# A change to a kernel

A Trainium2 kernel in raw Bass. Each change is traced through the code before it is run; then its result is given, and at the end why.

## The inputs

From the reference program:

~~~python
kernel_name = 'mk_seq_postln_d1_jaxref_r4_8a79c0'
~~~

The reference program's inputs, by name, type and shape:

~~~text
L0_attn_hidden_states: float32 [8, 1024, 256]
L0_attn_w_in: float32 [1024, 256]
L0_attn_w_conv: float32 [512, 1, 4]
L0_attn_w_xproj: float32 [96, 512]
L0_attn_w_dt: float32 [512, 64]
L0_attn_b_dt: float32 [512]
L0_attn_A_log: float32 [512, 16]
L0_attn_D: float32 [512]
L0_attn_w_out: float32 [256, 512]
L0_ffn_W_qkv: float32 [256, 768]
L0_ffn_b_qkv: float32 [768]
L0_ffn_W_gate: float32 [256, 8]
L0_ffn_b_gate: float32 [8]
L0_ffn_W_experts: float32 [8, 256, 256]
L0_ffn_b_experts: float32 [8, 256]
~~~

## The kernel

This version passes the check below. Parts that the changes do not touch are left out, as marked.

~~~python
from contextlib import ExitStack
import concourse.bass as bass
from concourse import mybir
F32 = mybir.dt.float32
BF16 = mybir.dt.bfloat16
F32R = mybir.dt.float32r
ALU = mybir.AluOpType
ACT = mybir.ActivationFunctionType
AX = mybir.AxisListType
P = 128
NB = 8
T = 1024
TT = T // P
H = 256
KH = H // P
DIN = 512
M = DIN // P
NS = 16
R = 64
KC = 4
PAD = KC - 1
HALF = 512
HEADS = 16
HD = H // HEADS
E = 8
QR = 6 * HD
# ... lines 27 to 29 left out
VC = 32
# ... lines 31 to 33 left out
def layer_norm_stats(dve, stats, ln, chain, value):
    mean_e, mean_o, dev_e, dev_o = (stats[:, :, i] for i in (1, 4, 2, 5))
    dve.tensor_tensor(ln[:, 0, :], mean_e, mean_o, ALU.add).then_inc(chain, 1)
    dve.tensor_tensor(ln[:, 2, :], mean_e, mean_o, ALU.subtract).then_inc(chain, 1)
    dve.tensor_tensor(ln[:, 1, :], dev_e, dev_o, ALU.add).then_inc(chain, 1)
    dve.wait_ge(chain, value(3))
    dve.scalar_tensor_tensor(out=ln[:, 2, :], in0=ln[:, 2, :], scalar=0.25, in1=ln[:, 2, :],
                             op0=ALU.mult, op1=ALU.mult).then_inc(chain, 1)
    dve.tensor_scalar(ln[:, 0, :], ln[:, 0, :], 0.5, None, ALU.mult).then_inc(chain, 1)
    dve.wait_ge(chain, value(4))
    return dve.scalar_tensor_tensor(out=ln[:, 1, :], in0=ln[:, 1, :], scalar=1.0 / H, in1=ln[:, 2, :],
                                    op0=ALU.mult, op1=ALU.add)
def mamba_phase(nc, d):
    with ExitStack() as ctx:
        def sb(name, shape, dt=F32):
            return ctx.enter_context(nc.sbuf_tensor(name, shape, dt))
        def sem(name):
            return ctx.enter_context(nc.semaphore(name))
        ps = ctx.enter_context(nc.psum_tensor("ps1", [P, 8, HALF], F32))
        def pair(i):
            return ps[:, 2 * i:2 * i + 2, :].rearrange("p a b -> p (a b)")
# ... lines 55 to 57 left out
        w_out = sb("w_out", [P, M, H])
# ... lines 59 to 67 left out
        x_nat = sb("x_nat", [P, TT, H])
# ... lines 69 to 131 left out
        s_ve = sem("mean_var_done")
# ... lines 133 to 170 left out
        def _(pool):
            pool.sem_inc(s_zc, 4)
# ... lines 173 to 176 left out
            for m in range(M):
                pool.tensor_scalar(d_diag[:, m, :], ident[:, :], d_col[:, m:m + 1], None, ALU.mult).then_inc(s_const, 1)
            pool.wait_ge(s_a, 1)
            pool.tensor_scalar(a_col[:, :, :], a_col[:, :, :], -1.0, None, ALU.mult).then_inc(s_const, 1)
            pool.wait_ge(s_const, CONSTS)
            def conv_pool(b):
# ... lines 183 to 185 left out
                for j in range(KC):
                    tap = sp_x[:, j % 2, :] if j else conv[m]
                    weight = w_conv[:, m, j:j + 1].broadcast_to([P, T])
                    mult = pool.tensor_tensor(tap, h_raw[:, m, j:j + T], weight, ALU.mult)
                    if j:
                        mult.then_inc(s_cvp, 1)
                        pool.wait_ge(s_cvp, at + (2 * j - 1))
                        pool.tensor_tensor(conv[m], conv[m], tap, ALU.add).then_inc(s_cvp if j < KC - 1 else s_cvpd, 1)
                        if j < KC - 1:
                            pool.wait_ge(s_cvp, at + 2 * j)
            def softplus_pool(b):
# ... lines 197 to 199 left out
                pool.tensor_tensor(sp_d[m], sp_e[m], ones, ALU.add).then_inc(s_spp, 1)
# ... lines 201 to 206 left out
                pool.tensor_tensor(sp_d[m], sp_l[m], sp_d[m], ALU.add).then_inc(s_spp, 1)
                pool.wait_ge(s_spp, b * 4 + 4)
                pool.wait_ge(s_relu, b * M + (m + 1))
                pool.tensor_tensor(delta[:, m, :], delta[:, m, :], sp_d[m], ALU.add).then_inc(s_dlp, 1)
            with pool.Fori(0, NB) as b:
                conv_pool(b)
                softplus_pool(b)
                for m in range(M):
# ... lines 215 to 218 left out
                    pool.tensor_tensor(u[:, m, :], delta[:, m, :], hs[:, m, :], ALU.mult).then_inc(s_u, 1)
                for mp in range(M // 2):
                    with pool.Fori(0, NS // 2) as n2:
                        for k in range(2):
                            i = b * UNITS + n2 * 2 + (mp * NS + k)
                            for mi in range(2):
# ... lines 225 to 227 left out
                                pool.tensor_tensor(zC[:, mi, :], z[:, mi, :], c_rows[:, k, :], ALU.mult).then_inc(s_zc, 1)
        @block.tensor
        def _(pe):
            pe.sem_inc(s_y, 2)
# ... lines 232 to 234 left out
            def rows(i, n):
                pe.wait_ge(s_dbx, i * 2 + 2)
                for half in range(2):
                    mm = pe.matmul(ps[:, 4 + half, :], sel_of(n), bc_parts[:, half * HALF:(half + 1) * HALF],
                                   start=True, stop=True)
                mm.then_inc(s_b, 1)
                pe.wait_ge(s_cs, i + 1)
                for half in range(2):
                    mm = pe.matmul(ps[:, 6 + half, :], sel_of(n + NS), bc_parts[:, half * HALF:(half + 1) * HALF],
                                   start=True, stop=True)
                mm.then_inc(s_c, 1)
            def add(i, mi, last=False):
                pe.wait_ge(s_zc, i * 2 + (mi + 5))
                for half in range(2):
                    mm = pe.matmul(ps[:, 2 * mi + half, :], ident[:, :], zC[:, mi, half * HALF:(half + 1) * HALF],
                                   start=False, stop=last, skip_group_check=True)
                mm.then_inc(s_y, 1)
            def in_proj(m, to):
                for half in range(2):
                    for k in range(KH):
                        mm = pe.matmul(ps[:, 2 * to + half, :], w_in[:, k, m * P:(m + 1) * P],
                                       xT[:, k, half * HALF:(half + 1) * HALF], start=(k == 0), stop=(k == KH - 1))
                mm.then_inc(s_in, 1)
            def out_proj(b):
                for t in range(TT):
                    for m in range(M):
                        mm = pe.matmul(ps[:, (6 if t < 4 else 4) + t % 4 // 2, (t % 2) * H:(t % 2 + 1) * H],
                                       yg[:, m, t * P:(t + 1) * P], w_out[:, m, :], start=(m == 0), stop=(m == M - 1))
                    if t % 4 == 3:
                        mm.then_inc(s_o, 1)
            def batch(b, first):
# ... lines 266 to 279 left out
                for j, m in enumerate(CONV_END):
                    pe.wait_ge(s_hs, b * M + (j + 1))
                    for half in range(2):
                        mm = pe.matmul(ps[0:R + 2 * NS, 4 + half, :], w_xp[:, m, :], hs[:, m, half * HALF:(half + 1) * HALF],
                                       start=(j == 0), stop=(j == M - 1))
                mm.then_inc(s_xp, 1)
                pe.wait_ge(s_dt, b + 1)
                for m in range(M):
# ... lines 288 to 291 left out
                    for half in range(2):
                        mm = pe.matmul(ps[:, 2 * ((m + 3) % M) + half, :], w_dt[:, m * P:(m + 1) * P],
                                       dt[:, half * HALF:(half + 1) * HALF], start=True, stop=True)
                    mm.then_inc(s_dtp, 1)
# ... lines 296 to 305 left out
                for mp in range(M // 2):
# ... lines 307 to 311 left out
                    for mi in range(2):
                        for half in range(2):
                            pe.matmul(ps[:, 2 * mi + half, :], d_diag[:, 2 * mp + mi, :],
# ... lines 315 to 321 left out
                    with pe.Fori(0, NS // 2 - 1) as n2:
                        for k in range(2):
                            n = n2 * 2 + k
                            add(i0 + n, 0)
                            rows(i0 + n + 2, n + 2)
                            add(i0 + n, 1)
                    for n in (NS - 2, NS - 1):
                        add(i0 + n, 0, n == NS - 1)
                        if not mp:
                            rows(i0 + n + 2, n + 2 - NS)
                        add(i0 + n, 1, n == NS - 1)
# ... lines 333 to 340 left out
        def _(act):
            act.sem_inc(s_cs, 1)
# ... lines 343 to 345 left out
            def gate_silu(b, m):
                act.wait_ge(s_in, b * (2 * M) + (M + m + 1))
                act.activation(s_res[:, m, :], pair(m % 2), ACT.Silu).then_inc(s_ev, 1)
# ... lines 349 to 351 left out
            def inv_std(b):
                act.wait_ge(s_ve, b + 1)
                act.activation(rstd[:, :], ln[:, 1, :], ACT.Ln, bias=eps_col[:, :]).then_inc(s_lv, 1)
                act.wait_ge(s_lv, b + 1)
                act.activation(rstd[:, :], rstd[:, :], ACT.Exp, scale=-0.5).then_inc(s_rs, 1)
            def batch(b, first):
                for j, m in enumerate(ORDER):
                    act.wait_ge(s_in, b * (2 * M) + (j + 1))
                    act.activation(h_raw[:, m, PAD:PAD + T], pair(m), ACT.Copy).then_inc(s_ev, 1)
# ... lines 361 to 367 left out
                act.activation(dt[:, :], pair(2)[0:R, :], ACT.Copy).then_inc(s_dt, 1)
                for m in range(M):
                    act.wait_ge(s_dtp, b * M + (m + 1))
                    pr = pair((m + 3) % M)
                    act.activation(sp_e[m], pr, ACT.Abs, bias=b_dt[:, m:m + 1]).then_inc(s_abs, 1)
                for m in (M - 1, 0, 1, 2):
                    act.wait_ge(s_abs, b * M + (m + 1))
                    act.activation(sp_e[m], sp_e[m], ACT.Exp, scale=-1.0).then_inc(s_exp, 1)
# ... lines 376 to 380 left out
                for mp in range(M // 2):
# ... lines 382 to 384 left out
                    with act.Fori(0, NS // 2) as n2:
                        for k in range(2):
                            i = b * UNITS + n2 * 2 + (mp * NS + k)
                            for mi in range(2):
                                m = 2 * mp + mi
                                act.wait_ge(s_z, i * 2 + (mi + 1))
                                act.activation(dA[:, mi, :], delta[:, m, :], ACT.Exp,
                                               scale=a_col[:, m, ds(n2 * 2 + k, 1)]).then_inc(s_da, 1)
                                if mi == 0:
                                    act.wait_ge(s_c, i + 1)
                                    act.wait_ge(s_zc, i * 2 + 2)
                                    act.activation(c_rows[:, k, :], pair(3), ACT.Copy).then_inc(s_cs, 1)
                    if mp == 0 and not first:
                        inv_std(b - 1)
# ... lines 399 to 401 left out
            inv_std(NB - 1)
        @block.vector
        def _(dve):
            dve.sem_inc(s_z, 2)
            dve.sem_inc(s_dbx, 2)
            dve.wait_ge(s_w, WEIGHTS)
            dve.wait_ge(s_const, CONSTS)
            def conv_dve(b):
                for j, m in enumerate(ORDER[1:]):
                    dve.wait_ge(s_ev, b * (2 * M) + (j + 2))
                    dve.tensor_scalar(conv[m], h_raw[:, m, 0:T], w_conv[:, m, 0:1], None, ALU.mult).then_inc(s_cv, 1)
                    for tap in range(1, KC):
                        dve.wait_ge(s_cv, b * ((M - 1) * (KC - 1)) + (j * (KC - 1) + tap))
                        dve.scalar_tensor_tensor(out=conv[m], in0=h_raw[:, m, tap:tap + T], scalar=w_conv[:, m, tap:tap + 1],
                                                 in1=conv[m], op0=ALU.mult, op1=ALU.add)\
                           .then_inc(s_cv if tap < KC - 1 else s_cvd, 1)
            def split_bc(b):
                dve.wait_ge(s_xp, b + 1)
                bc = pair(2)[R:R + 2 * NS, :]
# ... lines 421 to 429 left out
            def softplus_end(b):
                for m in range(M):
                    dve.wait_ge(s_abs, b * M + (m + 1))
                    dve.tensor_scalar(delta[:, m, :], pair((m + 3) % M), b_dt[:, m:m + 1], 0.0, ALU.add, ALU.max).then_inc(s_relu, 1)
                tiles = M - 1
                st = b * (3 * tiles)
                for m in range(tiles):
                    dve.wait_ge(s_exp, b * M + (m + 2))
                    dve.tensor_scalar(sp_d[m], sp_e[m], 1.0, -1.0, ALU.add, ALU.add).then_inc(s_spc, 1)
# ... lines 439 to 441 left out
                for m in range(tiles):
                    dve.wait_ge(s_spc, st + (tiles + m + 1))
                    dve.wait_ge(s_ln, b * M + (m + 2))
                    dve.tensor_tensor(sp_d[m], sp_l[m], sp_d[m], ALU.add).then_inc(s_spc, 1)
                    dve.wait_ge(s_spc, st + (2 * tiles + m + 1))
                    dve.wait_ge(s_relu, b * M + (m + 1))
                    dve.tensor_tensor(delta[:, m, :], delta[:, m, :], sp_d[m], ALU.add).then_inc(s_dl, 1)
            def residual(b):
                dve.wait_ge(s_xn, (b + 1) * 16)
                for i in range(2):
                    dve.wait_ge(s_o, b * 2 + (i + 1))
                    to = x_nat[:, 4 * i:4 * i + 4, :].rearrange("p t h -> p (t h)")
                    dve.tensor_tensor(to, to, pair(3 - i), ALU.add).then_inc(s_r, 1)
# ... lines 455 to 458 left out
                layer_norm_stats(dve, stats, ln, s_lns, lambda k: b * (TT + 5) + (TT + k)).then_inc(s_ve, 1)
            def ln_out(b):
                dve.wait_ge(s_rs, b + 1)
                for t in range(TT):
                    dve.tensor_scalar(x_nat[:, t, :], x_nat[:, t, :], ln[:, 0, t:t + 1], rstd[:, t:t + 1],
                                      ALU.subtract, ALU.mult).then_inc(s_x1, 1)
            def scan(b, mp, n):
# ... lines 466 to 468 left out
                for mi in range(2):
                    dve.wait_ge(s_z, i * 2 + (mi + 1))
                    dve.tensor_tensor(dBx[:, mi, :], u[:, 2 * mp + mi, :], pair(2), ALU.mult).then_inc(s_dbx, 1)
                for mi in range(2):
# ... lines 473 to 475 left out
                    dve.tensor_tensor_scan(z[:, mi, :], dA[:, mi, :], dBx[:, mi, :], 0.0,
                                           ALU.mult, ALU.add).then_inc(s_z, 1)
            def gate(b, mp):
                dve.wait_ge(s_y, b * (M * NS) + ((mp + 1) * 2 * NS + 2))
                for mi in range(2):
                    dve.tensor_tensor(yg[:, 2 * mp + mi, :], s_res[:, 2 * mp + mi, :], pair(mi), ALU.mult).then_inc(s_yg, 1)
# ... lines 482 to 504 left out
def attention_phase(nc, d):
    with ExitStack() as ctx:
        def sb(name, shape, dt=F32):
            return ctx.enter_context(nc.sbuf_tensor(name, shape, dt))
        def sem(name):
            return ctx.enter_context(nc.semaphore(name))
        ps = ctx.enter_context(nc.psum_tensor("ps2", [P, 8, HALF], F32))
        def pair(i):
            return ps[:, 2 * i:2 * i + 2, :].rearrange("p a b -> p (a b)")
        GV = H + E
        QUARTERS = P // VC
        w_qk = sb("w_qk", [P, 2, KH, 2 * H], F32R)
        w_vg = sb("w_vg", [P, 2, KH, GV], F32R)
        w_e = sb("w_e", [P, 2, KH, E * H], F32R)
        b_e = sb("b_e", [E, H])
# ... lines 520 to 522 left out
        low = sb("low", [P, E, E])
        eps_col = sb("eps_col2", [P, 1])
        x_in = sb("x_in", [P, TT, H])
        acc = sb("acc", [P, TT, H])
        x1T = sb("x1T", [P, 2, KH, T], F32R)
        qk_parts = sb("qk_parts", [P, 3, 2, T], BF16)
        q_st = sb("q_st", [QM, HEADS, T], BF16)
        k_st = sb("k_st", [QM, HEADS, T], BF16)
        v_all = sb("v_all", [P, TT, H])
        v_h = sb("v_h", [P, TT, VC])
        gate = sb("gate", [P, TT, E])
        g_one = sb("g_one", [P, 3, TT])
        comb = sb("comb", [P, TT, E])
        neg_max = sb("neg_max", [P, TT])
        m_rest = sb("m_rest", [P, 2, TT])
        m_bf = sb("m_bf", [P, 2, TT], BF16)
        m_parts = sb("m_parts", [P, 3, TT])
        m_rows = sb("m_rows", [3 * TT, P], BF16)
# ... lines 541 to 546 stand in the diff
        o_sb = sb("o_sb", [P, T // QUARTERS])
        r_sum = sb("r_sum", [P, 2, QUARTERS, 1])
        att = sb("att", [P, TT, H])
        stats = sb("stats2", [P, TT, 6])
        ln = sb("ln2", [P, 3, TT])
        rstd = sb("rstd2", [P, TT])
        s_wq = sem("qk_weights_loaded")
        s_w = sem("weights_loaded2")
        s_const = sem("constants_ready2")
        s_wh = sem("weights_high_part")
        s_ws = sem("weights_split")
        s_x = sem("x1_loaded")
        s_xh = sem("x1T_high_part")
        s_xt = sem("x1_transposed")
        s_xte = sem("x1T_ready")
        s_qk = sem("qk_proj_done")
        s_sp = sem("qk_split_step")
        s_parts = sem("qk_parts_done")
        s_qst = (sem("qk_parts_stored_even"), sem("qk_parts_stored_odd"))
        s_stk = sem("stacks_loaded")
        s_v = sem("v_gate_proj_done")
        s_ve = sem("v_gate_taken")
        s_g = sem("gate_step")
        s_gl = sem("gate_logits_shifted")
        s_ge = sem("gate_exp_done")
        s_rk = sem("gate_ranked")
        s_cb = sem("combine_done")
# ... lines 574 to 581 stand in the diff
        s_mx = sem("max_done")
        s_ms = sem("max_split_step")
        s_mp = sem("max_parts_done")
        s_mt = sem("max_transposed")
        s_mr = sem("max_rows_ready")
        s_md = sem("max_rows_stacked")
        s_st = sem("scoresT_ready")
        s_p = sem("probs_ready")
        s_vh = sem("v_head_ready")
        s_pv = sem("pv_tile_done")
        s_o = sem("o_taken")
        s_ot = sem("o_transposed")
        s_rc = sem("row_sum_inverted")
        s_nm = sem("head_normalised")
        s_at = sem("attention_added")
        s_lns = sem("ln2_step")
        s_mv = sem("mean_var_done2")
        s_lv = sem("log_var_done2")
        s_rs = sem("rstd_done2")
        s_y = sem("out_tile_done")
        s_done = sem("out_stored")
# ... lines 603 to 611 stand in the diff
        def _(sp):
            def load_x(b):
                sp.dma_start(x_in[:, :, :], d["x1"][ds(b, 1)].rearrange("o (t p) h -> p (o t) h", p=P)).then_inc(s_x, 16)
            load_x(0)
            sp.dma_start(ident[:, :], d["ident"]).then_inc(s_wq, 16)
            sp.dma_start(raw_qk, d["w_qk"].rearrange("(k p) n -> p k n", p=P)).then_inc(s_wq, 16)
            sp.dma_start(b_qk[:, :], d["b_qk"]).then_inc(s_wq, 16)
            for dst, src in ((raw_vg, d["w_vg"]), (raw_e, d["w_e"])):
                sp.dma_start(dst, src.rearrange("(k p) n -> p k n", p=P)).then_inc(s_w, 16)
            for dst, src in ((b_e, d["b_e"]), (b_vg, d["b_vg"].broadcast_to([P, GV]))):
                sp.dma_start(dst[:, :], src).then_inc(s_w, 16)
            sp.dma_start(low[:, :, :], d["low"]).then_inc(s_w, 16)
            sp.sem_inc(s_done, 16)
            sp.sem_inc(s_md, 16)
            sp.sem_inc(s_qst[0], 16)
            sp.sem_inc(s_qst[1], 16)
# ... lines 628 to 632 left out
            def load_stacks(b):
                sp.wait_ge(s_qst[0], (b + 1) * (16 * KH) + 16)
                sp.wait_ge(s_qst[1], (b + 1) * (16 * KH) + 16)
                for j in range(6):
                    for stack, part, first in ((q_st, QPART[j], 0), (k_st, KPART[j], H)):
                        sp.dma_start(stack[j * HD:(j + 1) * HD, :, :],
                                     d["qk"][part, first:first + H, :].rearrange("(h r) t -> r h t", r=HD)).then_inc(s_stk, 16)
            def max_rows(b, h):
                sp.wait_ge(s_mr, b * HEADS + h + 2)
                for part in range(3):
                    sp.dma_start(q_st[QR + part:QR + part + 1, ds(h, 1), :].rearrange("p o (c q) -> p (o c) q", q=P),
                                 m_rows[part * TT:(part + 1) * TT, :]).then_inc(s_md, 16)
            def store_out(b):
                sp.wait_ge(s_y, (b + 1) * TT)
                sp.dma_start(d["out"][ds(b, 1)].rearrange("o (t p) h -> p (o t) h", p=P), att[:, :, :]).then_inc(s_done, 16)
            store_parts(0)
# ... lines 649 to 655 stand in the diff
                store_parts(b + 1)
                sp.wait_ge(s_p, (b + 1) * (HEADS * 2 * TT) + 2)
                load_stacks(b + 1)
                store_out(b)
            with sp.Fori(0, HEADS) as h:
                max_rows(NB - 1, h)
            store_out(NB - 1)
            sp.wait_ge(s_done, (NB + 1) * 16)
# ... lines 664 to 669 stand in the diff
            pool.wait_ge(s_const, 2)
            pool.memset(v_h[:, :, HD:HD + 1], 1.0).then_inc(s_const, 1)
# ... lines 672 to 677 stand in the diff
                        pool.wait_ge(s_pv, (b * HEADS + h) * TT + last)
                        pool.tensor_copy(v_h[:, first:last, 0:HD], v_all[:, first:last, ds(h * HD, HD)]).then_inc(s_vh, 1)
        @block.tensor
        def _(pe):
            pe.wait_ge(s_wq, 16 * 3)
            def head(stack, rows, h, first, n):
                return stack[0:rows, ds(h, 1), first:first + n].rearrange("p o c -> p (o c)")
            def scores(b, h, qt, half):
                g = b * HEADS + h
                if half == 0:
                    pe.wait_ge(s_mx, g * TT + (qt + 1))
                mm = pe.matmul(ps[:, 2 * (qt % 2) + half, :], head(q_st, QR, h, qt * P, P),
                               head(k_st, QR, h, half * HALF, HALF), start=True, stop=True)
                if half == 1:
                    mm.then_inc(s_sc, 1)
            def turn_max(b, h, normalised):
                pe.wait_ge(s_nm, normalised + 1)
                pe.wait_ge(s_mp, b * HEADS + h + 1)
                pe.transpose(ps[0:3 * TT, 7, 0:P], m_parts[:, :, :].rearrange("p c t -> p (c t)"), ident[:, :]).then_inc(s_mt, 1)
            def scores_t(b, h, kt, half):
                g = b * HEADS + h
# ... lines 699 to 701 left out
                pe.matmul(ps[:, 4 + half, :], head(k_st, QM, h, kt * P, P),
                          head(q_st, QM, h, half * HALF, HALF), start=True, stop=True).then_inc(s_st, 1)
            def weigh_v(b, h, kt):
                g = b * HEADS + h
# ... lines 706 to 711 left out
                for j in range(QUARTERS):
                    mm = pe.matmul(ps[VC * j:VC * (j + 1), 6, 0:n], v_h[:, kt, :], probs[:, kt, j * n:(j + 1) * n],
                                   start=(kt == 0), stop=(kt == TT - 1), skip_group_check=True)
                mm.then_inc(s_pv, 1)
            def turn_o(b, h, turned=False):
                g = b * HEADS + h
# ... lines 718 to 720 left out
                pe.wait_ge(s_nm, g + 1)
                for i in range(2):
                    mm = pe.transpose(ps[:, 7, i * P:(i + 1) * P], o_sb[:, i * P:(i + 1) * P], ident[:, :])
                mm.then_inc(s_ot, 1)
            def turn_x(b, k):
                pe.wait_ge(s_x, (b + 1) * 16)
                pe.wait_ge(s_mx, b * (HEADS * TT) + 2)
                for t in range(TT):
                    mm = pe.transpose(ps[:, 2 * k + t // 4, (t % 4) * P:(t % 4 + 1) * P],
                                      x_in[:, t, k * P:(k + 1) * P], ident[:, :])
                mm.then_inc(s_xt, 1)
            def qk_proj(b, mt, half):
# ... lines 733 to 736 left out
                for i, (k, w, x) in enumerate(TERMS):
                    mm = pe.matmul(ps[:, 2 * (mt % 2) + half, :], w_qk[:, w, k, mt * P:(mt + 1) * P],
                                   x1T[:, x, k, half * HALF:(half + 1) * HALF], start=(i == 0), stop=(i == len(TERMS) - 1))
                if half == 1:
                    mm.then_inc(s_qk, 1)
            def v_proj(b, t):
                if t < 4:
                    pe.wait_ge(s_parts, b * (2 * KH) + (3 + t // 2))
                else:
                    pe.wait_ge(s_ve, b * TT + (t - 3))
                for i, (k, w, x) in enumerate(TERMS):
                    mm = pe.matmul(ps[:, t % 4, 0:GV], x1T[:, x, k, t * P:(t + 1) * P], w_vg[:, w, k, :],
                                   start=(i == 0), stop=(i == len(TERMS) - 1))
                mm.then_inc(s_v, 1)
            def step(b, h, before, ahead, front):
                turned = ahead or h == HEADS - PRE
                for kt in range(TT):
                    for half in range(2):
                        scores_t(b, h, kt, half)
                        if ahead:
                            scores(b, h + PRE, kt, half)
                    if before and kt < 2:
                        weigh_v(b, h - 1, 5 + kt)
                    if before and kt == 1:
                        weigh_v(b, h - 1, TT - 1)
                    if kt >= 3:
                        weigh_v(b, h, kt - 3)
                    if turned and kt == 3:
                        turn_max(b, h + 1, b * HEADS + h - 1 if before else b * HEADS)
                    if before and kt == 6:
                        turn_o(b, h - 1, turned)
# ... lines 768 to 774 stand in the diff
                step(b, HEADS - 2, True, False, {} if not more else
                     {0: [(turn_x, (0,))], 1: [(turn_x, (1,))], 3: [(qk_proj, (0, 0))], 4: [(qk_proj, (0, 1))],
                      5: [(qk_proj, (1, 0))], 6: [(qk_proj, (1, 1))]})
                step(b, HEADS - 1, True, False, {} if not more else
                     {0: [(qk_proj, (2, 0))], 1: [(qk_proj, (2, 1))], 2: [(qk_proj, (3, 0))], 3: [(qk_proj, (3, 1))]})
                for kt in range(5, TT):
                    weigh_v(b, HEADS - 1, kt)
                if more:
# ... lines 783 to 801 stand in the diff
                            for half in range(2):
# ... lines 803 to 816 stand in the diff
                        mm.then_inc(s_eb, 1)
            for k in range(KH):
                turn_x(0, k)
            pe.wait_ge(s_ws, 1)
            for mt in range(2 * KH):
                for half in range(2):
                    qk_proj(0, mt, half)
            pe.wait_ge(s_ws, 3)
            pe.wait_ge(s_w, WEIGHTS)
            for t in range(4):
                v_proj(0, t)
            pe.wait_ge(s_const, CONSTS)
            experts(0)
            with pe.Fori(0, NB - 1) as b:
                heads(b, True)
                experts(b + 1)
            heads(NB - 1, False)
        @block.scalar
        def _(act):
            act.sem_inc(s_p, 2)
            act.sem_inc(s_mr, 1)
            act.sem_inc(s_o, 1)
            act.wait_ge(s_w, WEIGHTS)
            act.wait_ge(s_const, CONSTS)
            def exp_unit(b, h, kt, half):
                g = b * HEADS + h
                act.wait_ge(s_st, g * (2 * TT) + (2 * kt + half + 1))
                act.wait_ge(s_pv, g * TT + (kt + 1))
                act.activation(probs[:, kt, half * HALF:(half + 1) * HALF], ps[:, 4 + half, :], ACT.Exp,
                               scale=HD ** -0.5).then_inc(s_p, 1)
            def take_o(b, h):
                g = b * HEADS + h
                act.wait_ge(s_pv, g * TT + 2 * TT)
                act.wait_ge(s_ot, g + 1)
                act.activation(o_sb[:, :], ps[:, 6, 0:T // QUARTERS], ACT.Copy).then_inc(s_o, 1)
            def take_max(b, h):
                g = b * HEADS + h
                act.wait_ge(s_mt, g + 1)
                act.wait_ge(s_md, g * 48 + 16)
                act.activation(m_rows[:, :], ps[0:3 * TT, 7, 0:P], ACT.Copy).then_inc(s_mr, 1)
            def step(b, h, before, turned):
                for kt in range(TT):
                    for half in range(2):
                        exp_unit(b, h, kt, half)
                        if before and kt == 2 and half == 0:
                            take_o(b, h - 1)
                        if turned and kt == 4 and half == 0:
                            take_max(b, h + 1)
            def heads(b):
                step(b, 0, False, True)
                with act.Fori(1, HEADS - 1) as h:
                    step(b, h, True, True)
                step(b, HEADS - 1, True, False)
                take_o(b, HEADS - 1)
            def inv_std(b):
                act.wait_ge(s_mv, b + 1)
# ... lines 873 to 895 stand in the diff
            dve.wait_ge(s_wq, 16 * 3)
            def split_weights(i, parts, raw):
                dve.tensor_copy(parts[:, 0, :, :], raw).then_inc(s_wh, 1)
                dve.wait_ge(s_wh, i + 1)
                dve.tensor_tensor(parts[:, 1, :, :], raw, parts[:, 0, :, :], ALU.subtract).then_inc(s_ws, 1)
            def take_x(b, k):
                dve.wait_ge(s_xt, b * KH + (k + 1))
                dve.tensor_copy(x1T[:, 0, k, :], pair(k)).then_inc(s_xh, 1)
                dve.wait_ge(s_xh, b * KH + (k + 1))
                dve.tensor_tensor(x1T[:, 1, k, :], pair(k), x1T[:, 0, k, :], ALU.subtract).then_inc(s_xte, 1)
            def split_qk(b, mt):
                at = b * (2 * KH * 3) + mt * 3
                bias = b_qk[:, mt:mt + 1]
                part = [qk_parts[:, i, mt % 2, :] for i in range(3)]
                dve.wait_ge(s_qk, b * (2 * KH) + (mt + 1))
                dve.wait_ge(s_qst[mt % 2], b * (16 * KH) + (16 * (mt // 2) + 16))
                dve.tensor_scalar(part[0], pair(mt % 2), bias, None, ALU.add).then_inc(s_sp, 1)
                dve.wait_ge(s_sp, at + 1)
                dve.scalar_tensor_tensor(out=pair(mt % 2), in0=pair(mt % 2), scalar=bias, in1=part[0],
                                         op0=ALU.add, op1=ALU.subtract).then_inc(s_sp, 1)
                dve.wait_ge(s_sp, at + 2)
                dve.tensor_copy(part[1], pair(mt % 2)).then_inc(s_sp, 1)
                dve.wait_ge(s_sp, at + 3)
                dve.tensor_tensor(part[2], pair(mt % 2), part[1], ALU.subtract).then_inc(s_parts, 1)
            def split_max(b, h, stage):
                g = b * HEADS + h
# ... lines 922 to 938 left out
            def take_max(b, h, qt, before):
                if before and qt < 4:
                    split_max(b, h - 1, qt)
                    if qt == 0:
                        dve.wait_ge(s_ms, (b * HEADS + h - 1) * 4 + 2)
                dve.wait_ge(s_sc, (b * HEADS + h) * TT + (qt + 1))
                dve.tensor_reduce(neg_max[:, qt:qt + 1], pair(qt % 2), AX.X, ALU.max, negate=True).then_inc(s_mx, 1)
            def normalise(b, h):
                g = b * HEADS + h
                o = ps[:, 7, 0:2 * P].rearrange("p (i j c) -> p i j c", i=2, c=VC)
                to = att[:, :, ds(h * HD, HD)].rearrange("p (j i) c -> p i j c", i=2)
# ... lines 950 to 952 left out
                dve.tensor_tensor(to, o[:, :, :, 0:HD], r_sum[:, :, :, :].broadcast_to([P, 2, QUARTERS, HD]),
                                  ALU.mult).then_inc(s_nm, 1)
            def step(b, h, before):
                for qt in range(TT):
                    take_max(b, h + PRE, qt, True)
                    if qt == TT - 1 and before:
                        normalise(b, h - 1)
            def heads(b, more):
                dve.wait_ge(s_done, (b + 1) * 16)
                step(b, 0, False)
                with dve.Fori(1, HEADS - PRE) as h:
                    step(b, h, True)
                for stage in range(4):
                    split_max(b, HEADS - 1, stage)
                if more:
                    take_x(b + 1, 0)
                    take_x(b + 1, 1)
                    split_qk(b + 1, 0)
                normalise(b, HEADS - 3)
                if more:
                    for mt in (1, 2, 3):
                        split_qk(b + 1, mt)
                normalise(b, HEADS - 2)
                if more:
                    for t in range(4):
                        take_v(b + 1, t)
# ... lines 979 to 985 stand in the diff
                    dve.wait_ge(s_at, b * 4 + (t // 2 + 1))
                    dve.bn_stats(stats[:, t, :], att[:, t, :]).then_inc(s_lns, 1)
            def ln_stats(b):
                dve.wait_ge(s_lns, b * (TT + 5) + TT)
                layer_norm_stats(dve, stats, ln, s_lns, lambda k: b * (TT + 5) + (TT + k)).then_inc(s_mv, 1)
            def ln_out(b):
                dve.wait_ge(s_rs, b + 1)
                for t in range(TT):
                    dve.tensor_scalar(att[:, t, :], att[:, t, :], ln[:, 0, t:t + 1], rstd[:, t:t + 1],
                                      ALU.subtract, ALU.mult).then_inc(s_y, 1)
            def take_v(b, t):
                dve.wait_ge(s_v, b * TT + (t + 1))
                v = ps[:, t % 4, :]
                dve.tensor_tensor(v_all[:, t, :], v[:, 0:H], b_vg[:, 0:H], ALU.add)
                dve.tensor_tensor(gate[:, t, :], v[:, H:GV], b_vg[:, H:GV], ALU.add).then_inc(s_ve, 1)
            def experts(b, late):
# ... lines 1002 to 1004 left out
                dve.wait_ge(s_ve, (b + 1) * TT)
                dve.tensor_reduce(g_one[:, 0, :], gate[:, :, :], AX.X, ALU.max).then_inc(s_g, 1)
                dve.wait_ge(s_g, at + 1)
                dve.tensor_tensor(gate[:, :, :], gate[:, :, :], g_one[:, 0, :].unsqueeze(2).broadcast_to([P, TT, E]),
                                  ALU.subtract).then_inc(s_gl, 1)
                dve.wait_ge(s_ge, b + 1)
                dve.tensor_reduce(g_one[:, 1, :], gate[:, :, :], AX.X, ALU.add).then_inc(s_g, 1)
                dve.wait_ge(s_g, at + 2)
                dve.reciprocal(g_one[:, 2, :], g_one[:, 1, :]).then_inc(s_g, 1)
                dve.wait_ge(s_g, at + 3)
                dve.tensor_tensor(gate[:, :, :], gate[:, :, :], g_one[:, 2, :].unsqueeze(2).broadcast_to([P, TT, E]),
                                  ALU.mult).then_inc(s_g, 1)
                dve.wait_ge(s_g, at + 4)
                other = gate[:, :, :].unsqueeze(2).broadcast_to([P, TT, E, E])
                own = gate[:, :, :].unsqueeze(3).broadcast_to([P, TT, E, E])
                dve.tensor_tensor(g_cmp[:, 0, :, :, :], other, own, ALU.is_equal).then_inc(s_g, 1)
                dve.tensor_tensor(g_cmp[:, 1, :, :, :], other, own, ALU.is_gt)
                dve.wait_ge(s_g, at + 5)
                dve.tensor_tensor(g_cmp[:, 0, :, :, :], g_cmp[:, 0, :, :, :],
                                  low[:, :, :].unsqueeze(1).broadcast_to([P, TT, E, E]), ALU.mult).then_inc(s_g, 1)
                dve.wait_ge(s_g, at + 6)
                dve.tensor_tensor(g_cmp[:, 0, :, :, :], g_cmp[:, 0, :, :, :], g_cmp[:, 1, :, :, :], ALU.add).then_inc(s_g, 1)
                dve.wait_ge(s_g, at + 7)
                dve.tensor_reduce(g_cmp[:, 1, :, :, 0], g_cmp[:, 0, :, :, :], AX.X, ALU.add).then_inc(s_rk, 1)
# ... lines 1029 to 1070 stand in the diff
            for mt in range(2 * KH):
                split_qk(0, mt)
            dve.wait_ge(s_w, WEIGHTS)
            split_weights(1, w_vg, raw_vg)
            split_weights(2, w_e, raw_e)
            dve.wait_ge(s_const, CONSTS)
            for t in range(4):
                take_v(0, t)
            experts(0, None)
            with dve.Fori(0, NB - 1) as b:
                heads(b, True)
                experts(b + 1, b)
            heads(NB - 1, False)
            for i in range(4):
                add_experts(NB - 1, 2 * i, 2 * i + 2)
                ln_sums(NB - 1, 2 * i, 2 * i + 2)
            ln_stats(NB - 1)
# ... lines 1088 to 1091 left out
def kernel(**inputs):
# ... lines 1093 to 1105 left out
    low = np.broadcast_to(np.tril(np.ones((E, E), np.float32), -1), (P, E, E))
    arrays = {
# ... lines 1108 to 1113 left out
        "w_qk": qkv[:, 0:2 * H], "w_vg": np.concatenate([qkv[:, 2 * H:], a["L0_ffn_W_gate"]], axis=1),
        "b_qk": bq[0:2 * H].reshape(2 * KH, P).T, "b_vg": np.concatenate([bq[2 * H:], a["L0_ffn_b_gate"]])[None, :],
        "w_e": a["L0_ffn_W_experts"].transpose(1, 0, 2).reshape(H, E * H), "b_e": a["L0_ffn_b_experts"],
# ... lines 1117 to 1124 left out
    d["out"] = nc.dram_tensor("out", (NB, T, H), F32, kind="ExternalOutput").ap()
    d["x1"] = nc.dram_tensor("x1_scratch", (NB, T, H), F32, kind="Internal").ap()
# ... lines 1127 to 1130 left out
~~~

## The check

Each version is built for the chip and then run in the instruction-level simulator with its race detector on. The run must end, and the outputs must be finite and agree with the reference within bounds. A version can fail by a data race, a semaphore race, a deadlock, NaN or inf, wrong values, a read of memory that it has not written, or a refusal by the build. The simulator fills memory that was never written with NaN and refuses most reads of bytes that still belong to an earlier tile. The race detector takes semaphore waits and drains, with what follows from them, as order. Queue order serves between TensorE's matmuls and transposes, except in the row-tile case below; on another engine it does not order a compute instruction's write after an earlier compute instruction's read, whatever the distance. It also counts as data races, when nothing orders them, two engines on one PSUM bank and 32-partition quadrant, reads included; two matmuls from different row tiles of one tiling mode into one bank and quadrant; and two Pool instructions in which different Q7 cores both read or both write the same 16 partitions, the cores being counted from each operand's start partition. A wait on an engine's compute instruction covers its earlier compute instructions. Most reads of SBUF or PSUM bytes last written under another tensor's name are refused, padding included.

## Change 1, to the kernel above

~~~diff
--- before.py
+++ after.py
@@ -541,6 +541,7 @@
         probs = sb("probs", [P, TT, T])
         g_cmp = probs[:, 0, :].rearrange("p (s t e f) -> p s t e f", s=2, t=TT, e=E)
         combT = probs[0:E, 1, :]
+        scaled = probs[:, 2, :].rearrange("p (s e n) -> p s e n", s=2, e=2)
         raw_e = probs[:, 0:4, :].rearrange("p t n -> p (t n)").rearrange("p (k n) -> p k n", k=KH)
         raw_qk = probs[:, 4, :].rearrange("p (k n) -> p k n", k=KH)
         raw_vg = probs[:, 5, 0:KH * GV].rearrange("p (k n) -> p k n", k=KH)
@@ -574,8 +575,11 @@
         s_cbt = sem("combine_transposed")
         s_cbe = sem("combT_ready")
         s_ex = sem("expert_pair_done")
+        s_es = sem("expert_first_added")
         s_ea = sem("expert_pair_added")
-        s_es = sem("expert_first_added")
+        s_ec = sem("expert_pair_scaled")
+        s_pa = sem("scaled_expert_added")
+        s_fa = sem("expert_sums_joined")
         s_eb = sem("expert_bias_done")
         s_eba = sem("expert_bias_added")
         s_sc = sem("scores_ready")
@@ -603,9 +607,10 @@
         WEIGHTS = 16 * 5
         CONSTS = 4
         PRE = 2
-        EBANKS = 3
         EU = TT * E // 2
-        EARLY = tuple(u for u in range(EU - PRE * TT * 5 // 4, EU) if u % 5)
+        EARLY = EU - PRE * TT
+        EBANK = tuple((u + 4) % 8 if u < 8 else 4 + u % 3 for u in range(EU))
+        EPREV = tuple(max((v for v in range(u) if EBANK[v] == EBANK[u]), default=None) for u in range(EU))
         TERMS = tuple((k, w, x) for k in range(KH) for w, x in ((0, 0), (0, 1), (1, 0)))
         block = ctx.enter_context(nc.Block())
         @block.sync
@@ -649,7 +654,7 @@
             load_stacks(0)
             with sp.Fori(0, NB - 1) as b:
                 max_rows(b, 0)
-                sp.wait_ge(s_ea, (b + 1) * EU + EBANKS)
+                sp.wait_ge(s_fa, (b + 1) * TT)
                 load_x(b + 1)
                 with sp.Fori(1, HEADS) as h:
                     max_rows(b, h)
@@ -664,6 +669,7 @@
         @block.gpsimd
         def _(pool):
             pool.sem_inc(s_pv, TT)
+            pool.sem_inc(s_pa, 4)
             pool.memset(k_st[QR:QM, :, :], 1.0).then_inc(s_const, 1)
             pool.wait_ge(s_const, 1)
             pool.memset(v_h[:, :, HD:VC], 0.0).then_inc(s_const, 1)
@@ -672,6 +678,15 @@
             pool.memset(eps_col[:, :], EPS).then_inc(s_const, 1)
             pool.wait_ge(s_const, CONSTS)
             with pool.Fori(0, NB) as b:
+                for i in range(EU // 2):
+                    to = x_in[:, i // 2, :]
+                    done = b * EU + 2 * i + 4
+                    pool.wait_ge(s_ec, b * (EU // 2) + (i + 1))
+                    if i == EU // 4:
+                        pool.wait_ge(s_eba, b * 4 + 2)
+                    for e in range(2):
+                        pool.wait_ge(s_pa, done + e)
+                        pool.tensor_tensor(to, to, scaled[:, i % 2, e, :], ALU.add).then_inc(s_pa, 1)
                 with pool.Fori(0, HEADS) as h:
                     pool.wait_ge(s_ve, (b + 1) * TT)
                     for first, last in ((0, 5), (5, TT)):
@@ -768,7 +783,8 @@
                     for work, args in front.get(kt, ()):
                         work(b + 1, *args)
             def heads(b, more):
-                pe.wait_ge(s_ea, (b + 1) * EU + EBANKS)
+                used(b, EU - 2)
+                used(b, EU - 1)
                 step(b, 0, False, True, {})
                 with pe.Fori(1, HEADS - PRE) as h:
                     step(b, h, True, True, {})
@@ -783,19 +799,26 @@
                     for t in range(4):
                         v_proj(b + 1, t)
                 turn_o(b, HEADS - 1)
+            def used(b, u):
+                pe.wait_ge(s_ec if u % 2 else s_ea, b * (EU // 2) + (u // 2 + 1))
             def experts(b):
                 for t in range(4, TT):
                     v_proj(b, t)
                 for t in range(TT):
                     for e2 in range(E // 2):
                         u = t * (E // 2) + e2
-                        pe.wait_ge(s_ea, b * EU + (u + 1))
+                        if EPREV[u] is not None:
+                            used(b, EPREV[u])
+                        if u == 3:
+                            pe.wait_ge(s_nm, b * HEADS + 1)
+                        if u == 4:
+                            pe.wait_ge(s_ve, (b + 1) * TT)
                         for i, (k, w, x) in enumerate(TERMS):
-                            mm = pe.matmul(ps[:, 4 + u % EBANKS, :], x1T[:, x, k, t * P:(t + 1) * P],
+                            mm = pe.matmul(ps[:, EBANK[u], :], x1T[:, x, k, t * P:(t + 1) * P],
                                            w_e[:, w, k, e2 * 2 * H:(e2 + 1) * 2 * H], start=(i == 0), stop=(i == len(TERMS) - 1))
                         mm.then_inc(s_ex, 1)
-                        if u in EARLY:
-                            unit = EARLY.index(u)
+                        if u >= EARLY:
+                            unit = u - EARLY
                             if unit == 0:
                                 pe.wait_ge(s_stk, (b + 1) * (12 * 16))
                                 pe.wait_ge(s_eba, (b + 1) * 4)
@@ -803,14 +826,17 @@
                                 scores(b, unit // TT, unit % TT, half)
                             if unit == TT + 4:
                                 turn_max(b, 0, b * HEADS)
-                    if t == 0:
+                    if t == 1:
                         pe.wait_ge(s_cb, b + 1)
-                        pe.wait_ge(s_ve, (b + 1) * TT)
+                        used(b, 4)
+                        used(b, 5)
                         for q in range(TT):
                             mm = pe.transpose(ps[0:E, q // 4, (q % 4) * P:(q % 4 + 1) * P], comb[:, q, :], ident[:, :])
                         mm.then_inc(s_cbt, 1)
-                    if t == 1:
+                    if t == 2:
                         pe.wait_ge(s_cbe, b + 1)
+                        used(b, 6)
+                        used(b, 7)
                         for q in range(TT):
                             mm = pe.matmul(ps[:, q // 2, (q % 2) * H:(q % 2 + 1) * H], combT[:, q * P:(q + 1) * P],
                                            b_e[:, :], start=True, stop=True)
@@ -873,23 +899,34 @@
                 act.activation(rstd[:, :], ln[:, 1, :], ACT.Ln, bias=eps_col[:, :]).then_inc(s_lv, 1)
                 act.wait_ge(s_lv, b + 1)
                 act.activation(rstd[:, :], rstd[:, :], ACT.Exp, scale=-0.5).then_inc(s_rs, 1)
-            def gates(b):
+            def experts(b, late):
                 act.wait_ge(s_gl, b + 1)
                 act.activation(gate[:, :, :], gate[:, :, :], ACT.Exp).then_inc(s_ge, 1)
-                act.wait_ge(s_cbt, b + 1)
-                act.activation(combT, pair(0)[0:E, :], ACT.Copy).then_inc(s_cbe, 1)
-            gates(0)
-            take_max(0, 0)
+                act.wait_ge(s_cb, b + 1)
+                for u in range(1, EU, 2):
+                    i = u // 2
+                    act.wait_ge(s_ex, b * EU + (u + 1))
+                    act.wait_ge(s_pa, b * EU + (2 * i + 2))
+                    for e in range(2):
+                        mul = act.activation(scaled[:, i % 2, e, :], ps[:, EBANK[u], e * H:(e + 1) * H], ACT.Copy,
+                                             scale=comb[:, u // 4, 2 * (u % 4) + e:2 * (u % 4) + e + 1])
+                    mul.then_inc(s_ec, 1)
+                    if u == 7:
+                        act.wait_ge(s_cbt, b + 1)
+                        act.activation(combT, pair(0)[0:E, :], ACT.Copy).then_inc(s_cbe, 1)
+                    if u == 17 and late is not None:
+                        inv_std(late)
+                    if u == EU - 3:
+                        take_max(b, 0)
+                act.wait_ge(s_pa, (b + 1) * EU + 4)
+            experts(0, None)
             with act.Fori(0, NB - 1) as b:
                 heads(b)
-                gates(b + 1)
-                inv_std(b)
-                take_max(b + 1, 0)
+                experts(b + 1, b)
             heads(NB - 1)
             inv_std(NB - 1)
         @block.vector
         def _(dve):
-            dve.sem_inc(s_ea, EBANKS)
             dve.sem_inc(s_mx, 2)
             dve.sem_inc(s_ot, 1)
             dve.sem_inc(s_nm, 1)
@@ -979,7 +1016,8 @@
                 normalise(b, HEADS - 1)
             def add_experts(b, first, last):
                 dve.wait_ge(s_nm, (b + 1) * HEADS + 1)
-                dve.wait_ge(s_ea, (b + 1) * EU + EBANKS)
+                dve.wait_ge(s_fa, (b + 1) * TT)
+                dve.wait_ge(s_eba, (b + 1) * 4)
                 dve.tensor_tensor(att[:, first:last, :], att[:, first:last, :], acc[:, first:last, :], ALU.add).then_inc(s_at, 1)
             def ln_sums(b, first, last):
                 for t in range(first, last):
@@ -1029,42 +1067,55 @@
                 dve.wait_ge(s_rk, b + 1)
                 dve.scalar_tensor_tensor(out=comb[:, :, :], in0=g_cmp[:, 1, :, :, 0], scalar=1.5, in1=gate[:, :, :],
                                          op0=ALU.is_lt, op1=ALU.mult).then_inc(s_cb, 1)
+                def join(t):
+                    dve.wait_ge(s_pa, b * EU + (4 * t + 8))
+                    dve.wait_ge(s_ea, b * (EU // 2) + (2 * t + 2))
+                    if t == 3:
+                        dve.wait_ge(s_eba, (b + 1) * 4)
+                    dve.tensor_tensor(acc[:, t, :], acc[:, t, :], x_in[:, t, :], ALU.add).then_inc(s_fa, 1)
                 for t in range(TT):
                     if late is not None and t < 4:
                         add_experts(late, 2 * t, 2 * t + 2)
-                    for e in range(E):
-                        u = t * (E // 2) + e // 2
-                        if e % 2 == 0:
+                    for e2 in range(E // 2):
+                        u = t * (E // 2) + e2
+                        if e2 % 2 == 0:
+                            i = b * (EU // 2) + u // 2
+                            bank = ps[:, EBANK[u], :]
                             dve.wait_ge(s_ex, b * EU + (u + 1))
-                            if late is not None and e == 0:
-                                dve.wait_ge(s_at, late * 4 + (t // 2 + 1))
-                            if e:
-                                dve.wait_ge(s_ea, b * EU + (u + EBANKS))
-                            elif t == 2:
-                                dve.wait_ge(s_eba, (b + 1) * 4)
+                            if e2 == 0:
+                                if late is not None:
+                                    dve.wait_ge(s_at, late * 4 + (t // 2 + 1))
+                                dve.wait_ge(s_cb, b + 1)
+                                dve.tensor_scalar(acc[:, t, :], bank[:, 0:H], comb[:, t, 0:1], None, ALU.mult).then_inc(s_es, 1)
                             else:
-                                dve.wait_ge(s_cb, b + 1)
-                        else:
-                            dve.wait_ge(s_es, b * EU + (u + 1))
-                        dve.scalar_tensor_tensor(out=acc[:, t, :], in0=ps[:, 4 + u % EBANKS, (e % 2) * H:(e % 2 + 1) * H],
-                                                 scalar=comb[:, t, e:e + 1], in1=(acc if e else x_in)[:, t, :],
-                                                 op0=ALU.mult, op1=ALU.add).then_inc(s_ea if e % 2 else s_es, 1)
-                        if u in EARLY and e % 2 == 0:
-                            unit = EARLY.index(u)
+                                dve.wait_ge(s_ea, i)
+                                dve.scalar_tensor_tensor(out=acc[:, t, :], in0=bank[:, 0:H], scalar=comb[:, t, 2 * e2:2 * e2 + 1],
+                                                         in1=acc[:, t, :], op0=ALU.mult, op1=ALU.add).then_inc(s_es, 1)
+                        if u >= EARLY:
+                            unit = u - EARLY
                             take_max(b, unit // TT, unit % TT, unit >= TT)
+                        if e2 % 2 == 0:
+                            dve.wait_ge(s_es, i + 1)
+                            dve.scalar_tensor_tensor(out=acc[:, t, :], in0=bank[:, H:2 * H], scalar=comb[:, t, 2 * e2 + 1:2 * e2 + 2],
+                                                     in1=acc[:, t, :], op0=ALU.mult, op1=ALU.add).then_inc(s_ea, 1)
                     if t < 4 and late is not None:
                         ln_sums(late, 2 * t, 2 * t + 2)
-                    if t == 1:
+                    if t == 3:
+                        if late is not None:
+                            ln_stats(late)
                         dve.wait_ge(s_eb, b + 1)
-                        for i in range(4):
-                            if i == 0:
-                                dve.wait_ge(s_ea, b * EU + (8 + EBANKS))
-                            to = (x_in if i else acc)[:, 2 * i:2 * i + 2, :].rearrange("p t h -> p (t h)")
-                            dve.tensor_tensor(to, to, ps[:, i, :], ALU.add).then_inc(s_eba, 1)
-                    if t == 3 and late is not None:
-                        ln_stats(late)
-                    if t == 4 and late is not None:
+                        for k in (2, 3, 0, 1):
+                            if k < 2:
+                                dve.wait_ge(s_ea, b * (EU // 2) + 8)
+                                if k == 1:
+                                    dve.wait_ge(s_fa, b * TT + 3)
+                            to = (x_in if k > 1 else acc)[:, 2 * k:2 * k + 2, :].rearrange("p t h -> p (t h)")
+                            dve.tensor_tensor(to, to, ps[:, k, :], ALU.add).then_inc(s_eba, 1)
+                    if t:
+                        join(t - 1)
+                    if t == 5 and late is not None:
                         ln_out(late)
+                join(TT - 1)
             split_weights(0, w_qk, raw_qk)
             for k in range(KH):
                 take_x(0, k)
~~~

### Trace

1. The diff, in order:
- `scaled` is a new view of `probs[:, 2, :]`, 2x2x256.
- `s_es` moves, and `s_ec`, `s_pa` and `s_fa` are new.
- `EBANKS` goes. `EARLY` becomes 16, with tables `EBANK` and `EPREV`.
- SP: `load_x(b + 1)` now waits on `s_fa`.
- Pool: `sem_inc(s_pa, 4)` and 32 adds a batch into `x_in`.
- PE: `used`, new banks per pair, comb transposes at t == 1, bias matmuls at t == 2.
- ACT: `experts` replaces `gates`. It scales odd pairs into `scaled`, copies `combT`, and runs `inv_std` and `take_max`.
- DVE: the initial `s_ea` increment goes, and `add_experts` waits on `s_fa` and `s_eba`. Even pairs go to `acc`, `join(t)` adds `x_in`, and the bias order is (2, 3, 0, 1).

2. Tables. EU = 32 and PRE*TT = 16, so EARLY = 16. EBANK for u = 0..7 is 4,5,6,7,0,1,2,3. For u = 8, 9, 10, 11 it is 6,4,5,6, and for u = 29, 30, 31 it is 6,4,5. EPREV is None for u = 0..7, then 2, 0, 1, 8 for u = 8..11. `used(b, u)` asks for u//2+1 of `s_ea` (even) or `s_ec` (odd). Sixteen even and sixteen odd pairs a batch match b*16.

3. Does u = 3..7 overwrite something live? u = 3 (bank 7) waits `s_nm >= b*16+1`. That is the initial 1 plus all earlier heads, so the last `normalise` has read the bank. u = 4 (bank 0) waits `s_ve >= (b+1)*8`, after all `take_v` reads of banks 0-3. The transposes into banks 0-1 wait on used 4 and 5. The bias matmuls wait on `s_cbe` (ACT's read of banks 0-1) and on used 6 and 7. Each closes by its wait. For banks 4 to 6 at the batch boundary, the deciding waits are in left-out lines (706-711, 718-720).

4. Can `scores` at u >= 16 meet the bias? Unit 0 waits `s_eba >= (b+1)*4`, after the DVE's four bank reads. `turn_max` into bank 7 at u = 28 follows `used(b, 5)`, which covers ACT's read of u = 3.

5. The `scaled` ring. `s_pa` starts at 4, and pool iteration i waits for 2i+4 and then 2i+5, each exactly its own previous count. ACT waits 2i+2 before writing buffer i%2. For i = 2 that is 6, meaning pool iteration 0 is done; for i = 15 it is 32, meaning iterations 0 to 13 are done. The final wait of (b+1)*32+4 covers the whole batch before `exp_unit` writes `probs[:, 2, :]` again. The first write at b = 0 follows `s_ws >= 3` on PE and then `s_ex`, so `raw_e` has been read. Both scaled halves are written before the `s_ec` that the pool waits for, the second multiply carrying the increment.

6. `x_in` on the pool. SBUF operands only, all 128 partitions, so each core keeps its own slice. The Trainium skill's GPSIMD page bars only PSUM and says consecutive Pool instructions need a wait where another core's partitions are read. Here each add also waits for the last one. Rows 4..7 are touched from i = 8, which waits `s_eba >= b*4+2`; the DVE does k = 2, 3 on `x_in` rows 4..7 first. That ordering closes.

7. DVE even pairs at b = 0. u = 0 takes `s_ex >= 1`, writes `acc[:, 0, :]`, `s_es` = 1, waits 1, adds the second half, `s_ea` = 1. u = 2 waits `s_ea >= 1`, and `s_es` and `s_ea` reach 2. Columns 2*e2 and 2*e2+1 on DVE for e2 = 0, 2 and on ACT for e2 = 1, 3 cover all eight experts once.

8. The joins. The tail of the t loop is, in order: `ln_sums`, then `if t == 3:` with the bias block, then `if t: join(t - 1)`, then `ln_out(late)` at t == 5 if `late` is not None. By hand at b = 0:
- t = 0: no join, `s_fa` = 0.
- t = 1: `join(0)` waits `s_pa >= 8` (4 plus pool i = 0, 1) and `s_ea >= 2`. Both are reachable, and `s_fa` = 1.
- t = 2: `join(1)` waits `s_pa >= 12` and `s_ea >= 4`, and `s_fa` = 2.
- t = 3: pairs 12 and 14 give `s_ea` = 8. The bias block then comes before `join(2)`.

9. Inside that block, is every wait reachable? `s_eb >= 1`: PE passes t == 2 once used 6, 7 and `s_cbe` hold. ACT copies `combT` after its u = 7, when PE has issued the transposes, so it arrives. k = 2 and 3 run. k = 0 waits `s_ea >= 8`, which is met. k = 1 executes `dve.wait_ge(s_fa, b * TT + 3)`, so it needs 3 while `s_fa` stands at 2.

10. Who could supply the third increment? `s_fa` is a new name, so every use is in the diff. The only increment is in `join`, which the DVE alone executes, and there is no `sem_inc(s_fa, ...)`. The third is `join(2)`, placed by `if t: join(t - 1)` after the block in the same t = 3 trip. The DVE sits at the wait in front of the instruction that would satisfy it. No other engine touches the semaphore, so the wait is never met. Later batches would show the same gap, b*8+2 against b*8+3.

11. The rest follows from this stop. `s_eba` stays at 3, so PE halts at unit 0 of `scores`, which wants 4. ACT then lacks `s_ex`, the pool lacks `s_ec`, and SP waits on `s_fa`.

12. Is a race met earlier? `acc[:, 0:2, :]` in k = 0 follows `join(0)` and `join(1)`, because the `s_ea` increment of u = 14 comes after both and is awaited. `comb` is written by DVE before `s_cb`, which ACT awaits. Nothing printed before the stop is unordered.

13. Weighing: the bank reuse, the ring and the pool adds close by count. The self-wait at k = 1 is independent of timing and falls in batch 0 on every schedule. The forecast is a hang of the vector engine, with the other engines stopping behind it.

Verdict before the run: it deadlocks (chance of passing: 3 in 100).

### Result

The version deadlocked.

~~~text
DeadlockException: Deadlock detected!
simulate(): machine quiescent with 6 timeline(s) still parked — deadlock:
  Core 0: DVE waits for an instruction of its own.
  The program has branches, so an instruction said to be still to come may never run.
  Core 0: DVE is stuck at I-5913 (TensorTensor, kernel.py:1113): expert_sums_joined (Sem173) is 2 and must be >= 3. DVE I-5916 (TensorTensor, kernel.py:1075) would add 1, but comes 2 instructions after this wait, on the same engine; 13 more instructions would add to it.
  Core 0: PE is stuck at I-2900 (EventSemaphore, just before kernel.py:704): expert_bias_added (Sem175) is 3 and must be >= 4. DVE I-5913 (TensorTensor, kernel.py:1113) would add 1, but DVE is stuck at it; 4 more instructions would add to it.
  Core 0: ACT is stuck at I-4981 (EventSemaphore, just before kernel.py:911): expert_pair_done (Sem168) is 17 and must be >= 18. PE I-2909 (Matmult, kernel.py:817) would add 1, but comes 8 instructions after I-2900, where PE is stuck; 46 more instructions would add to it.
  Core 0: SP is stuck at I-2252 (DMACopy, kernel.py:648): max_rows_ready (Sem181) is 1 and must be >= 2. ACT I-5010 (Activation, kernel.py:882) would add 1, but comes 22 instructions after I-4981, where ACT is stuck; 5 more instructions would add to it.
  Core 0: PL is stuck at I-7099 (FusedRegOps, just before kernel.py:689): expert_pair_scaled (Sem171) is 8 and must be >= 9. ACT I-4983 (Activation, kernel.py:911) would add 1, but comes 2 instructions after I-4981, where ACT is stuck; 23 more instructions would add to it.
~~~

## Trying a fix

Steps 8 to 10 found it: `expert_sums_joined` is 2 and must be >= 3 at I-5913, the k = 1 bias add, while I-5916 is `join(2)`, later on DVE. The repair moves `join(t - 1)` ahead of the bias block, keeping the order that the 3 asks for on `acc` row 2.

~~~diff
--- before.py
+++ after.py
@@ -1101,4 +1101,6 @@
                     if t < 4 and late is not None:
                         ln_sums(late, 2 * t, 2 * t + 2)
+                    if t:
+                        join(t - 1)
                     if t == 3:
                         if late is not None:
@@ -1112,6 +1114,4 @@
                             to = (x_in if k > 1 else acc)[:, 2 * k:2 * k + 2, :].rearrange("p t h -> p (t h)")
                             dve.tensor_tensor(to, to, ps[:, k, :], ALU.add).then_inc(s_eba, 1)
-                    if t:
-                        join(t - 1)
                     if t == 5 and late is not None:
                         ln_out(late)
~~~

`join(2)` now raises `s_fa` to b*8+3 before k = 1. It needs `s_pa` at b*32+16, so pool iterations 0 to 5 and pairs through u = 11; none needs this batch's bias, since the pool first waits for `s_eba` at i = 8. `join(3)` still runs a trip later, after all four bias adds. Counts stay unchanged. The remaining risk is a race or stop in the later half of the batch, which the first run never reached. Chance of passing: 86 in 100.

The patched version passed the check.

The pass confirms that `join(2)` can run ahead of the bias block in all eight batches; the patched version was not run on a chip. The move cures the fault and keeps the wait for 3. It orders more than k = 1 needs: `ln_stats(late)` and the bias adds k = 2, 3 and 0 now also stand behind `join(2)`, and so behind Pool iteration 5, though only k = 1 waits for the 3. Calling `join(2)` just before the k = 1 wait is another place to mend, not tried.

## Why change 1 failed

The deciding rule comes from the code and the message: an in-order engine cannot pass a wait whose missing increments all stand behind it on that engine. The Trainium skill's TensorE page gives the vector queue as strict FIFO, so a chip would hang too (not run). Before the change the bias block waited for `s_ea` at b*EU + 8 + EBANKS, at the end of t = 1, when pairs 0 to 7 already stood ahead of it.

The trace in hindsight. The forecast was right. Steps 8 to 10 decided it. Step 11's "SP waits on `s_fa`" is false: SP stood earlier, in `max_rows(b, 0)`, on `s_mr`, because ACT had not reached `take_max(b, 0)`. The `s_fa` wait comes after that. Step 10's "No other engine touches the semaphore" is too wide: SP waits on `s_fa` before `load_x(b + 1)`, though only the DVE increments it, which is what the argument needs. What step 11 says of PE, ACT and Pool agrees with the message. Step 3 left the batch-boundary reuse of banks 4 to 6 open on left-out lines; the first run, stopped in batch 0, does not settle it, but the patched version passes the check.

To carry over. When a change adds a wait on a semaphore that only the same engine increments, run the loop body in written order and compare the count reached at the wait with its constant, especially where a helper called with `t - 1` stands after the wait.
